# A change to a kernel

A Trainium2 kernel in Tile. Each change is traced through the code before it is run; then its result is given, and at the end why.

## The inputs

The reference program's inputs, by name, type and shape:

~~~text
x: float32 [625, 1024]
src: int32 [20000]
dst: int32 [20000]
edge_type_2: int32 [20000]
L0_gnn_ln_weight: float32 [1024]
L0_gnn_W_rel: float32 [2, 1024, 286]
L0_gnn_W_root: float32 [1024, 286]
L0_gnn_conv_bias: float32 [286]
L0_gnn_wo_weight: float32 [286, 1024]
L0_ffn_rW: float32 [1024, 8]
L0_ffn_rb: float32 [8]
L0_ffn_W1: float32 [8, 1024, 256]
L0_ffn_b1: float32 [8, 256]
L0_ffn_W2: float32 [8, 256, 1024]
L0_ffn_b2: float32 [8, 1024]
L0_ffn_sW1: float32 [2, 1024, 256]
L0_ffn_sb1: float32 [2, 256]
L0_ffn_sW2: float32 [2, 256, 1024]
L0_ffn_sb2: float32 [2, 1024]
~~~

## The kernel

This version passes the check below. Parts that the changes do not touch are left out, as marked.

~~~python
from contextlib import ExitStack
import concourse.bass as bass
import concourse.tile as tile
from concourse import mybir
from concourse._compat import with_exitstack
from concourse.masks import make_identity
F32 = mybir.dt.float32
F16 = mybir.dt.float16
BF16 = mybir.dt.bfloat16
F32R = mybir.dt.float32r
I32 = mybir.dt.int32
I16 = mybir.dt.int16
AF = mybir.ActivationFunctionType
ALU = mybir.AluOpType
AX = mybir.AxisListType
N = 625
D = 1024
E = 20000
R = 2
F = 286
H = 256
NE = 8
NS = 2
TP = 125
NT = N // TP
KD = D // 128
EP = 125
EC = E // EP
WD = 63
DB = 2
SH = 313
PACK = 4096
ROUND = 1.5 * 2.0**23
DEG = E // N
SLACK = 384
LOW = [max(0, (EP * c - SLACK) // DEG) for c in range(EC)]
SPAN = (EP - 1 + 2 * SLACK) // DEG + 2
GROUPS = (4,) * 4 + (8,) * 18
assert sum(GROUPS) == EC and LOW[-1] + SPAN >= N
QC = 32
NJ = 11
NH2 = 3
NM2 = NH2 + 1
NQ = NJ - NM2
YB = 1024
HS = 64
QS = 32
NM = 5
FK = 96
NFK = 3
HK = H // 128
LN_EPS = 1e-5
T5_EPS = 1e-6
# ... lines 54 to 77 left out
):
    nc = tc.nc
    const = ctx.enter_context(tc.tile_pool(name="const", bufs=1))
    big = ctx.enter_context(tc.tile_pool(name="big", bufs=1))
    small = ctx.enter_context(tc.tile_pool(name="small", bufs=3))
    rows = ctx.enter_context(tc.tile_pool(name="rows", bufs=3))
    wts = ctx.enter_context(tc.tile_pool(name="wts", bufs=2))
    psum = ctx.enter_context(tc.tile_pool(name="psum", bufs=1, space=bass.MemoryType.PSUM))
    def ps_acc(name):
        return psum.tile([128, 512], F32, tag="acc", name=name, bufs=5)
    def ps_mm(name):
        return psum.tile([128, 512], F32, tag="mm", name=name, bufs=3)
    def bcast_rows(v, parts):
        return bass.AP(tensor=v.tensor, offset=v.offset, ap=[[0, parts], [1, v.shape[0]]])
    src_i = const.tile([EP, EC], I32, name="src_i")
    dst_i = const.tile([EP, EC], I32, name="dst_i")
    ety_i = const.tile([EP, EC], I32, name="ety_i")
# ... lines 95 to 97 left out
    xh = big.tile([TP, NT, D], F32, name="xh")
    for t in range(NT):
        nc.sync.dma_start(xh[:, t, :], x[t * TP : (t + 1) * TP, :])
    NV = KD + (NS + NE) * HK
    vec = const.tile([NV, 128], F32, name="vec")
# ... lines 103 to 105 left out
    cb = const.tile([TP, F], F32, name="cb")
    nc.scalar.dma_start(cb, bcast_rows(conv_bias, TP))
    rb_t = const.tile([TP, NE], F32, name="rb_t")
    nc.scalar.dma_start(rb_t, bcast_rows(rb, TP))
    b2x = const.tile([NS + NE, D], F32, name="b2x")
    nc.scalar.dma_start(b2x[:NS], sb2)
    nc.scalar.dma_start(b2x[NS:], b2)
    rw_t = const.tile([128, KD, NE], F32, name="rw_t")
    nc.scalar.dma_start(rw_t, rW.rearrange("(k p) e -> p k e", p=128))
    gnn = ExitStack()
    gbig = gnn.enter_context(tc.tile_pool(name="gbig", bufs=1))
    oneh = gnn.enter_context(tc.tile_pool(name="oneh", bufs=5))
    grow = gnn.enter_context(tc.tile_pool(name="grow", bufs=2))
    wg = gbig.tile([128, KD, R + 1, F], F32, name="wg")
# ... lines 120 to 122 left out
    wo_t = gbig.tile([FK, NFK, D], F32, name="wo_t")
    FL = F - 2 * FK
# ... lines 125 to 128 left out
    def load_expert(i):
        w1 = wts.tile([128, KD, H], F32, tag="w1", name=f"w1_{i}")
        w2 = wts.tile([128, HK, D], F32, tag="w2", name=f"w2_{i}")
        nc.sync.dma_start(w1, experts[i][0].rearrange("(k p) h -> p k h", p=128))
        nc.sync.dma_start(w2, experts[i][1].rearrange("(k p) d -> p k d", p=128))
        loaded[i] = (w1, w2)
    KEYS = R * N
    iota = const.tile([128, KEYS], F16, name="iota")
    nc.gpsimd.iota(iota, pattern=[[1, KEYS]], base=0, channel_multiplier=0,
                   allow_small_or_imprecise_dtypes=True)
    ident = const.tile([128, 128], F32, name="ident")
    make_identity(nc, ident)
    lower = const.tile([TP, NE, NE], F32, name="lower")
# ... lines 142 to 144 left out
    srcf = const.tile([EP, EC], F32, name="srcf")
    nc.vector.tensor_copy(srcf, src_i)
    key = const.tile([EP, EC], F32, name="key")
    nc.vector.scalar_tensor_tensor(key, ety_i, float(N), dst_i, op0=ALU.mult, op1=ALU.add)
    def rsqrt(v, scale, eps, name):
        c = small.tile([TP, 4], F32, tag="rsq", name=name)
        nc.vector.tensor_scalar(c[:, 0:1], v, scale, eps, op0=ALU.mult, op1=ALU.add)
        nc.scalar.activation(c[:, 1:2], c[:, 0:1], AF.Sqrt)
        nc.vector.reciprocal(c[:, 2:3], c[:, 1:2])
        nc.vector.scalar_tensor_tensor(c[:, 3:4], c[:, 2:3], c[:, 0:1], c[:, 2:3],
                                       op0=ALU.mult, op1=ALU.mult)
        nc.vector.tensor_scalar(c[:, 3:4], c[:, 3:4], -0.5, 1.5, op0=ALU.mult, op1=ALU.add)
        r = small.tile([TP, 1], F32, tag="rsqo", name=name + "o")
        nc.vector.tensor_mul(r, c[:, 2:3], c[:, 3:4])
        return r
    def layernorm(row, h, name):
        st = small.tile([TP, 2, 6], F32, tag="st", name=name + "s")
        for s in range(2):
            nc.vector.bn_stats(st[:, s, :], row[:, s * 512 : (s + 1) * 512])
        mv = small.tile([TP, 2], F32, tag="mv", name=name + "m")
        nc.vector.bn_aggr(mv, st.rearrange("p a b -> p (a b)"))
        rstd = rsqrt(mv[:, 1:2], 1.0, LN_EPS, name + "r")
        nc.vector.tensor_scalar(h, row, mv[:, 0:1], rstd, op0=ALU.subtract, op1=ALU.mult)
    vT = const.tile([128, NV], F32, name="vT")
    def transpose_vec():
        p = ps_mm("p_vec")
        nc.tensor.transpose(p[:, :NV], vec, ident[:NV, :NV])
        nc.vector.tensor_copy(vT, p[:, :NV])
    hns = {}
    def norms(t):
        h = rows.tile([TP, D], F32, tag="h", name=f"h_{t}")
        layernorm(xh[:, t, :], h, f"ln1_{t}")
        hn = grow.tile([TP, D], F32, tag="hn", name=f"hn_{t}", bufs=1)
        ss = small.tile([TP, 1], F32, tag="ss", name=f"ss_{t}")
        nc.scalar.activation(hn, h, AF.Square, accum_out=ss)
        r2 = rsqrt(ss, 1.0 / D, T5_EPS, f"t5_{t}")
        nc.scalar.activation(hn, h, AF.Copy, scale=r2)
        nc.vector.tensor_add(xh[:, t, :], xh[:, t, :], h)
        hns[t] = hn
    nT = big.tile([128, KD, N], F32, tag="actT", name="nT")
# ... lines 185 to 197 left out
    CT = gbig.tile([128, NM, KEYS], F32, name="CT")
    PASSES = [(0, 418), (418, 418), (836, KEYS - 836)]
    def count_pass(i, between):
        c0, cn = PASSES[i]
        accs = [ps_acc(f"cnt_{i}_{m}") for m in range(NM)]
        for c in range(EC):
            oh_s = oneh.tile([EP, NM * 128], F16, tag="oh_s", name=f"ohs_{i}_{c}")
            nc.vector.tensor_scalar(oh_s, iota[:EP, : NM * 128], srcf[:, c : c + 1], None,
                                    op0=ALU.is_equal)
            oh_k = oneh.tile([EP, 418], F16, tag="oh_k", name=f"ohk_{i}_{c}")
# ... lines 208 to 218 left out
    P = gbig.tile([128, NM, R, F + 1], F32, name="P")
    nc.gpsimd.memset(P[:, :, :, F : F + 1], 1.0)
    agg = gbig.tile([TP, NT, F], F32, name="agg")
    rows_of = [min(128, N - 128 * m) for m in range(NM)]
    def project():
        for m in range(NM):
            n = rows_of[m]
            for r in range(R):
                p = ps_mm(f"p_rel_{m}_{r}")
                for k in range(KD):
                    nc.tensor.matmul(p[:n, :F], nT[:, k, m * 128 : m * 128 + n], wg[:, k, r, :],
                                     start=(k == 0), stop=(k == KD - 1))
                nc.scalar.copy(P[:n, m, r, :F], p[:n, :F])
        for d in range(NT):
            p = ps_mm(f"p_root_{d}")
            for k in range(KD):
                nc.tensor.matmul(p[:TP, :F], nT[:, k, d * TP : (d + 1) * TP], wg[:, k, R, :],
                                 start=(k == 0), stop=(k == KD - 1))
            nc.vector.tensor_add(agg[:, d, :], p[:TP, :F], cb)
    def aggregate(d, r):
        p = ps_mm(f"p_agg_{d}_{r}")
        at = r * N + d * TP
        for m in range(NM):
            n = rows_of[m]
            nc.tensor.matmul(p[:TP, : F + 1], CT[:n, m, at : at + TP], P[:n, m, r, :],
                             start=(m == 0), stop=(m == NM - 1))
        inv = small.tile([TP, 2], F32, tag="inv", name=f"inv_{d}_{r}")
        nc.vector.tensor_scalar(inv[:, 0:1], p[:TP, F : F + 1], 1.0, None, op0=ALU.max)
        nc.vector.reciprocal(inv[:, 1:2], inv[:, 0:1])
        nc.vector.scalar_tensor_tensor(agg[:, d, :], p[:TP, :F], inv[:, 1:2], agg[:, d, :],
                                       op0=ALU.mult, op1=ALU.add)
    els = {}
    def elu(d):
        z = agg[:, d, :]
        lo = grow.tile([TP, F], F32, tag="lo", name=f"lo_{d}")
        nc.vector.tensor_scalar(lo, z, 0.0, None, op0=ALU.min)
        nc.scalar.activation(lo, lo, AF.Exp)
        el = grow.tile([TP, NFK * FK], F32, tag="el", name=f"el_{d}", bufs=3)
        nc.vector.memset(el[:, F:], 0.0)
        nc.vector.tensor_scalar(el[:, :F], z, 0.0, None, op0=ALU.max)
        nc.vector.scalar_tensor_tensor(el[:, :F], lo, -1.0, el[:, :F], op0=ALU.add, op1=ALU.add)
        els[d] = el
    h2s = {}
    def output_proj(d):
# ... lines 263 to 266 left out
        eT = grow.tile([FK, NFK, TP], F32, tag="eT", name=f"eT_{d}")
        nc.scalar.copy(eT, pv)
        for s in range(2):
            cols = slice(s * 512, (s + 1) * 512)
            p = ps_acc(f"p_y_{d}_{s}")
            for k in range(NFK):
                n = FK if k < NFK - 1 else FL
                nc.tensor.matmul(p[:TP, :], eT[:n, k, :], wo_t[:n, k, cols],
                                 start=(k == 0), stop=(k == NFK - 1))
            nc.vector.tensor_add(xh[:, d, cols], xh[:, d, cols], p[:TP, :])
        h2 = rows.tile([TP, D], F32, tag="h", name=f"h2_{d}")
        layernorm(xh[:, d, :], h2, f"ln2_{d}")
        h2s[d] = h2
    def between0(c):
        t, at = divmod(c, EC // NT)
        if at == 8:
            norms(t)
        if at == 24:
            if t == 0:
                transpose_vec()
            to_columns(t, hns[t], nT, True)
# ... lines 288 to 293 left out
    h2T = big.tile([128, KD, N], F32, tag="actT", name="h2T")
    gates = const.tile([TP, NT, NE], F32, name="gates")
    def gate(d):
        p = ps_mm(f"p_gate_{d}")
        for k in range(KD):
            nc.tensor.matmul(p[:TP, :NE], h2T[:, k, d * TP : (d + 1) * TP], rw_t[:, k, :],
                             start=(k == 0), stop=(k == KD - 1))
        nc.vector.tensor_add(gates[:, d, :], p[:TP, :NE], rb_t)
# ... lines 302 to 310 left out
    hid = ctx.enter_context(tc.tile_pool(name="hid", bufs=2))
    for d in range(NT):
        gate(d)
    w = const.tile([TP, NT, NS + NE], F32, name="w")
    wT = const.tile([NS + NE, N], F32, name="wT")
    def route():
# ... lines 317 to 319 left out
        above = const.tile(full, F32, name="above")
        equal = const.tile(full, F32, name="equal")
# ... lines 322 to 325 left out
        sel = const.tile([TP, NT, NE], F32, name="sel")
        nc.vector.tensor_reduce(sel, above, axis=AX.X, op=ALU.add)
        nc.vector.tensor_scalar(sel, sel, 1.5, None, op0=ALU.is_lt)
        top = const.tile([TP, NT], F32, name="top")
        nc.vector.tensor_reduce(top, gates, axis=AX.X, op=ALU.max)
        ex = const.tile([TP, NT, NE], F32, name="ex")
# ... lines 332 to 335 left out
        tot = const.tile([TP, NT], F32, name="tot")
        nc.vector.tensor_reduce(tot, ex, axis=AX.X, op=ALU.add)
        inv = const.tile([TP, NT], F32, name="tot_inv")
        nc.vector.reciprocal(inv, tot)
        nc.vector.memset(w[:, :, :NS], 1.0 / NS)
        nc.vector.tensor_mul(w[:, :, NS:], ex, inv[:, :, None].to_broadcast(wide))
    def output_biases():
# ... lines 343 to 348 left out
        for d in range(NT):
            for s in range(2):
                cols = slice(s * 512, (s + 1) * 512)
                p = ps_acc(f"p_b2_{d}_{s}")
                nc.tensor.matmul(p[:TP, :], wT[:, d * TP : (d + 1) * TP], b2x[:, cols],
                                 start=True, stop=True)
                nc.vector.tensor_add(xh[:, d, cols], xh[:, d, cols], p[:TP, :])
    hTs = {}
    CUTS = ((0, 313), (313, N))
    def expert_in(i):
        w1, _ = loaded[i]
        hT = hid.tile([128, HK, N], F32, tag="hT", name=f"hT_{i}")
        for t in range(HK):
            b = KD + i * HK + t
            for a, z in CUTS:
                p = ps_mm(f"p_h_{i}_{t}_{a}")
                for k in range(KD):
                    nc.tensor.matmul(p[:, : z - a], w1[:, k, t * 128 : (t + 1) * 128],
                                     h2T[:, k, a:z], start=(k == 0), stop=(k == KD - 1))
                nc.scalar.activation(hT[:, t, a:z], p[:, : z - a], AF.Gelu, bias=vT[:, b : b + 1])
        hTs[i] = hT
    def expert_out(i, store):
        _, w2 = loaded[i]
        for d in range(NT):
            for s in range(2):
                cols = slice(s * 512, (s + 1) * 512)
                p = ps_acc(f"p_o_{i}_{d}_{s}")
                for k in range(HK):
                    nc.tensor.matmul(p[:TP, :], hTs[i][:, k, d * TP : (d + 1) * TP], w2[:, k, cols],
                                     start=(k == 0), stop=(k == HK - 1))
                nc.vector.scalar_tensor_tensor(xh[:, d, cols], p[:TP, :], w[:, d, i : i + 1],
                                               xh[:, d, cols], op0=ALU.mult, op1=ALU.add)
                if store:
                    nc.gpsimd.dma_start(out[d * TP : (d + 1) * TP, cols], xh[:, d, cols])
    for i in range(len(experts)):
        load_expert(i)
# ... lines 385 to 393 left out
def sparse_kernel(
    ctx: ExitStack,
    tc: tile.TileContext,
    flag,
# ... lines 398 to 417 left out
):
    nc = tc.nc
    def pool(stack, name, bufs=1, side="left", **kw):
        return stack.enter_context(tc.tile_pool(name=name, bufs=bufs, side=side,
                                                reuse_waits="tile", **kw))
    const = pool(ctx, "const")
    small = pool(ctx, "small", 3)
    banks_of = ExitStack()
    psum, nacc = [banks_of.enter_context(tc.tile_pool(name="psum", bufs=1, space=bass.MemoryType.PSUM))], [3]
    dram = ctx.enter_context(tc.tile_pool(name="dram", bufs=1, space=bass.MemoryType.DRAM))
    h2d = dram.tile([N, D], F32, name="h2d")
    x1d = dram.tile([N, D], F32, name="x1d")
    yt = dram.tile([2 * YB, D], F32, name="yt")
    def ps_acc(name):
        return psum[0].tile([128, 512], F32, tag="acc", name=name, bufs=nacc[0])
    def ps_mm(name):
        return psum[0].tile([128, 512], F32, tag="mm", name=name, bufs=3)
    def bcast_rows(v, parts):
        return bass.AP(tensor=v.tensor, offset=v.offset, ap=[[0, parts], [1, v.shape[0]]])
    gnn = ExitStack()
    gbig = pool(gnn, "gbig")
    gsum = pool(gnn, "gsum")
    rows = pool(gnn, "rows", NT)
    grow = pool(gnn, "grow", 2)
    cnts = ExitStack()
    cbig = pool(cnts, "cbig")
    crow = pool(cnts, "crow", 2)
    front = ExitStack()
    fbig = pool(front, "fbig", side="right")
    oneh = pool(front, "oneh", 5, side="right")
    PARTS = (slice(0, 112), slice(112, TP))
    hot = fbig.tile([128, 128], BF16, name="hot")
    nil = fbig.tile([1, 512], BF16, name="nil")
    nc.vector.memset(nil, 0.0)
    nc.vector.memset(hot, 1.0)
    EH = EC // 2
    rows_i = {}
    for name, v, eng in (("ety", edge_type, nc.sync), ("dst", dst, nc.scalar), ("src", src, nc.sync)):
        ti = (crow.tile([EH, 2 * EP], I32, tag="rest", name=f"{name}_i") if v is not src
              else grow.tile([EH, 2 * EP], I32, tag="lo", name=f"{name}_i"))
        eng.dma_start(ti, v.rearrange("(c p) -> c p", p=2 * EP))
        rows_i[name] = ti
    NV = KD + (NS + NE) * HK
    vec = fbig.tile([NV, 128], F32, name="vec")
    lnw = fbig.tile([KD, 128], F32, name="lnw")
    nc.scalar.dma_start(lnw, ln_w.rearrange("(k p) -> k p", p=128))
    xh = gsum.tile([128, NT, D], F32, name="xh")
    wg = fbig.tile([128, KD, R + 1, F], F32, name="wg")
    def load_x(t, n):
        nc.sync.dma_start(xh[:, t : t + n, :], bass.AP(tensor=x.tensor, offset=x.offset + t * TP * D,
                                                       ap=[[D, 128], [TP * D, n], [1, D]]))
    def load_w(r, w, *ks):
        for k in ks or (slice(0, KD),):
            nc.sync.dma_start(wg[:, k, r, :], w.rearrange("(k p) f -> p k f", p=128)[:, k])
# ... lines 472 to 476 left out
    for r in PARTS:
        nc.sync.dma_start(xh[r, NT - 1, :], x[(NT - 1) * TP + r.start : (NT - 1) * TP + r.stop, :])
    load_w(1, W_rel[1])
    load_w(R, W_root)
    low = fbig.tile([EH, 2, 2], F32, name="low")
    nc.gpsimd.iota(low[:, 0], pattern=[[EP, 2]], base=-SLACK, channel_multiplier=2 * EP,
                   allow_small_or_imprecise_dtypes=True)
    ident = const.tile([128, 128], F32, name="ident")
    make_identity(nc, ident)
    iota = fbig.tile([128, 128], F16, name="iota")
    nc.gpsimd.iota(iota, pattern=[[1, 128]], base=0, channel_multiplier=0,
                   allow_small_or_imprecise_dtypes=True)
    KR = 2 * SPAN
    onec = const.tile([128, 1], F32, name="onec")
    sixteenth = const.tile([TP, NT], F32, name="sixteenth")
    for t in range(NT):
        nc.gpsimd.memset(sixteenth[:, t : t + 1], 16.0 ** -t)
    mask = const.tile([TP, NT], I32, name="mask")
    for m in range(NT):
        nc.gpsimd.memset(mask[:, m : m + 1], 15 << 4 * m)
    lower = const.tile([TP, NE, NE], F32, name="lower")
    nc.gpsimd.iota(lower, pattern=[[1, NE], [-1, NE]], base=0, channel_multiplier=0,
                   allow_small_or_imprecise_dtypes=True)
    below = const.tile([TP, TP], F16, name="below")
    nc.gpsimd.iota(below, pattern=[[1, TP]], base=0, channel_multiplier=-1,
                   allow_small_or_imprecise_dtypes=True)
    it = const.tile([TP, 128], F16, name="it")
    nc.gpsimd.iota(it, pattern=[[1, 128]], base=0, channel_multiplier=0,
                   allow_small_or_imprecise_dtypes=True)
    tid = const.tile([TP, 2, NT], F16, name="tid")
# ... lines 507 to 509 left out
    kt = const.tile([1, 3, nt], F32, name="kt")
# ... lines 511 to 517 left out
    kq = const.tile([1, 4], F32, name="kq")
    nc.gpsimd.iota(kq, pattern=[[1, 4]], base=0, channel_multiplier=0, allow_small_or_imprecise_dtypes=True)
    nc.vector.memset(onec, 1.0)
    epsc = {}
    for i, eps in enumerate((LN_EPS, T5_EPS)):
        epsc[eps] = const.tile([TP, 1], F32, name=f"eps_{i}")
        nc.vector.memset(epsc[eps], eps)
    root = const.tile([TP, 1], F32, name="root")
    table = nc.scalar.activation(root, epsc[LN_EPS], AF.Sqrt)
    nc.gpsimd.memset(vec, 0.0)
    nc.gpsimd.dma_start(vec[KD : KD + NS * HK], sb1.rearrange("e (t p) -> (e t) p", p=128))
    nc.gpsimd.dma_start(vec[KD + NS * HK : NV], b1.rearrange("e (t p) -> (e t) p", p=128))
    cb = gbig.tile([TP, F], F32, name="cb")
    nc.sync.dma_start(cb, bcast_rows(conv_bias, TP))
    rb_t = const.tile([128, 2], F32, name="rb_t")
    nc.vector.memset(rb_t, 0.0)
# ... lines 534 to 536 left out
    join = const.tile([128, QC], F32, name="join")
# ... lines 538 to 540 left out
    bd = dram.tile([3, NS + NE, D], F32, name="bd")
# ... lines 542 to 545 left out
    b23 = const.tile([3 * QC, D], BF16, name="b23")
    def bias_parts():
        b2x = io.tile([3 * QC, D], F32, tag="io", name="b2x")
        nc.vector.memset(b2x, 0.0)
        for j in range(3):
            nc.gpsimd.dma_start(b2x[j * QC : j * QC + 3 * (NS + NE)], bd.rearrange("i e d -> (i e) d"))
        b2h = rt.tile([3 * QC, D], BF16, name="b2h")
        for j in range(3):
            with tc.issue_after(named.ins):
                nc.vector.tensor_copy(b2h, b2x)
            nc.scalar.copy(b23[j * QC : (j + 1) * QC], b2h[j * QC : (j + 1) * QC])
            if j < 2:
                nc.vector.tensor_sub(b2x, b2x, b2h)
    rw_t = const.tile([128, KD, QC], F32, name="rw_t")
    nc.vector.memset(rw_t[:, :, NE:], 0.0)
    nc.gpsimd.dma_start(rw_t[:, :, :NE], rW.rearrange("(k p) e -> p k e", p=128))
    wo_t = gbig.tile([128, 2, D], F32, name="wo_t")
    FL = F - QC
    nc.sync.dma_start(wo_t, wo[:256].rearrange("(t p) m -> p t m", p=128))
    agg = gbig.tile([128, NT, F], F32, name="agg")
    wo_4 = agg.rearrange("p t f -> p (t f)")[:, :D]
    nc.sync.dma_start(wo_4, bass.AP(tensor=wo.tensor, offset=wo.offset + FL * D,
                                    ap=[[0, 4], [D, QC], [1, D]]))
    wo_r = gbig.tile([128, D], F32R, name="wo_r")
    less = fbig.tile([128, 1], F32, name="less")
    for g in range(4):
        nc.gpsimd.memset(less[g * QC : (g + 1) * QC], -float(g % 2))
    def last_rows():
        with tc.issue_after(outs[-1].ins):
            nc.scalar.copy(wo_r, wo_4)
        nc.vector.scalar_tensor_tensor(wo_r, wo_r.bitcast(F32), less, wo_4, op0=ALU.mult, op1=ALU.add)
    zero = fbig.tile([128, 512], F32, name="zero")
# ... lines 578 to 580 left out
    SP_, KW_, VV_ = range(3)
    cols = fbig.tile([EP, 3, EC, 2], F16, name="cols")
    def edge_columns():
        rowf = crow.tile([EH, 2, 2 * EP], F32, tag="ct", name="rowf")
# ... lines 585 to 597 left out
    def key_columns(v, behind):
        with tc.issue_after(behind.ins):
            nc.scalar.copy(cols[:, KW_], pairs(v))
    def pairs(v):
        return v[:, :, None].to_broadcast([EP, EC, 2])
    def source_columns(v, behind):
        q = grow.tile([EP, 2, EC], F32, tag="el", name="q", bufs=3)
        with tc.issue_after(behind.ins):
            nc.vector.tensor_scalar(q[:, 0], v, -float(TP // 2), 1.0 / TP, op0=ALU.add, op1=ALU.mult)
        nc.vector.tensor_scalar(q[:, 1], q[:, 0], ROUND, -ROUND, op0=ALU.add, op1=ALU.add)
        nc.vector.scalar_tensor_tensor(cols[:, SP_], pairs(q[:, 1]), -float(TP), pairs(v),
                                       op0=ALU.mult, op1=ALU.add)
        nc.vector.tensor_scalar(cols[:, VV_].bitcast(I16), pairs(q[:, 1]), 4096.0, 7168.0,
                                op0=ALU.mult, op1=ALU.add)
    flagf = const.tile([1, 2], F32, name="flagf")
    deg = const.tile([TP, R * NT], F32, name="deg")
    def check():
        p = ps_mm("p_deg")
        nc.tensor.matmul(p[:1, : R * NT], onec[:TP], deg, start=True, stop=True)
        nc.vector.tensor_reduce(flagf[:, 0:1], p[:1, : R * NT], axis=AX.X, op=ALU.add)
        nc.vector.tensor_scalar(flagf[:, 0:1], flagf[:, 0:1], float(E), None, op0=ALU.not_equal)
    def rsqrt(v, eps, name, n=1):
        c = small.tile([TP, 4, NT], F32, tag="rsq", name=name)
        c = [c[:, i, :n] for i in range(4)]
        with ExitStack() as order:
            if n == 2:
                order.enter_context(tc.issue_after(second[1].ins))
            nc.scalar.activation(c[3], v, AF.Sqrt, bias=epsc[eps])
        nc.vector.reciprocal(c[0], c[3])
        nc.vector.scalar_tensor_tensor(c[1], v, eps, c[0], op0=ALU.add, op1=ALU.mult)
        nc.vector.scalar_tensor_tensor(c[2], c[1], -0.5, c[0], op0=ALU.mult, op1=ALU.mult)
        r = small.tile([TP, NT], F32, tag="rsqo", name=name + "o")[:, :n]
        nc.vector.scalar_tensor_tensor(r, c[2], 1.5, c[0], op0=ALU.add, op1=ALU.mult)
        return r
    def layernorm(row, h, name):
        st = small.tile([TP, 2, 6], F32, tag="st", name=name + "s")
        for s in range(2):
            nc.vector.bn_stats(st[:, s, :], row[:, s * 512 : (s + 1) * 512])
        mv = small.tile([TP, 2], F32, tag="mv", name=name + "m")
        nc.vector.bn_aggr(mv, st.rearrange("p a b -> p (a b)"))
        rstd = rsqrt(mv[:, 1:2], LN_EPS, name + "r")
        nc.vector.tensor_scalar(h, row, mv[:, 0:1], rstd, op0=ALU.subtract, op1=ALU.mult)
    vT = const.tile([128, NV], F32, name="vT")
    lT = const.tile([128, KD], F32, name="lT")
    def transpose_lnw():
        p = ps_mm("p_lnw")
        nc.tensor.transpose(p[:, :KD], lnw, ident[:KD, :KD])
        nc.scalar.copy(lT, p[:, :KD])
    def transpose_vec():
        p = ps_mm("p_vec")
        nc.tensor.transpose(p[:, :NV], vec, ident[:NV, :NV])
        nc.vector.tensor_copy(vT, p[:, :NV])
    hs = {}
    mv = const.tile([TP, NT, 2], F32, name="mv1")
    rstd = const.tile([TP, NT], F32, name="rstd")
    sc2 = const.tile([TP, 2, NT], F32, name="sc2")
    HALF = 576
    def spread(t, after):
        st = small.tile([TP, 2, 6], F32, tag="st", name=f"st_{t}")
        for s in range(2):
            with tc.issue_after(after.ins):
                nc.vector.bn_stats(st[:, s, :], xh[:TP, t, s * 512 : (s + 1) * 512])
        nc.vector.bn_aggr(mv[:, t, :], st.rearrange("p a b -> p (a b)"))
    def first_row():
        x0 = xh[:TP, 0, :]
        h = rows.tile([TP, D], F32, tag="h", name="h_0")
        part = fbig.tile([TP, 3], F32, name="part")
        with tc.issue_after(behind.ins):
            nc.vector.tensor_reduce(part[:, 0:1], x0[:, :HALF], axis=AX.X, op=ALU.add)
        with tc.issue_after(table.ins):
            nc.scalar.activation(h[:, HALF:], x0[:, HALF:], AF.Identity, accum_out=part[:, 1:2])
        last = nc.vector.tensor_scalar(part[:, 2:3], part[:, 0:1], part[:, 1:2], -1.0 / D, op0=ALU.add, op1=ALU.mult)
        moved = nc.scalar.activation(h[:, :384], x0[:, :384], AF.Identity, bias=part[:, 2:3])
        with tc.issue_after(last.ins):
            last = nc.vector.tensor_scalar(h[:, 384:], x0[:, 384:], part[:, 2:3], None, op0=ALU.add)
        hs[0] = h
        return last, moved
    def stats(t):
        spread(t, second[0] if t > 1 else first)
        neg = small.tile([TP, 1], F32, tag="neg", name=f"neg_{t}")
        last = nc.vector.tensor_scalar(neg, mv[:, t, 0:1], -1.0, None, op0=ALU.mult)
        h = rows.tile([TP, D], F32, tag="h", name=f"h_{t}")
        own, rest = (slice(0, 384), slice(384, D)) if t < 2 else (slice(0, D), None)
        with ExitStack() as order:
            if t == 1:
                order.enter_context(tc.issue_after(evicted[0].ins))
            moved = nc.scalar.activation(h[:, own], xh[:TP, t, own], AF.Identity, bias=neg)
        if rest:
            with tc.issue_after(last.ins):
                last = nc.vector.tensor_scalar(h[:, rest], xh[:TP, t, rest], neg, None, op0=ALU.add)
        if t == 1:
            second.extend((last, moved))
        hs[t] = h
        return last
    def scales(a, b):
        n = b - a
        var = mv[:, a:b, 1]
        nc.vector.tensor_copy(rstd[:, a:b], rsqrt(var, LN_EPS, f"ln1_{a}", n))
        ms = small.tile([TP, NT], F32, tag="ms", name=f"ms_{a}")
        nc.vector.tensor_mul(ms[:, :n], var, rstd[:, a:b])
        nc.vector.tensor_mul(ms[:, :n], ms[:, :n], rstd[:, a:b])
        r = rsqrt(ms[:, :n], T5_EPS, f"t5_{a}", n)
        nc.vector.tensor_mul(sc2[:, 0, a:b], r, rstd[:, a:b])
        nc.vector.tensor_mul(sc2[:, 1, a:b], sc2[:, 0, a:b], sixteenth[:, a:b])
    def add_h(t):
        nc.vector.scalar_tensor_tensor(xh[:TP, t, :], hs[t], rstd[:, t : t + 1], xh[:TP, t, :],
                                       op0=ALU.mult, op1=ALU.add)
    evicted, second = [], []
    nT = fbig.tile([128, KD, N], F32, name="nT")
    def to_columns(t, row, colT, scaled):
        for g in range(2):
# ... lines 709 to 716 left out
            elif scaled:
                for k in range(4):
                    a = nc.scalar.activation(o[:, k, :], pv[:, k, :], AF.Copy, scale=lT[:, k : k + 1])
            else:
                nc.scalar.copy(o, pv)
        if scaled and t == 0:
            evicted.extend((a, v))
    CT = cbig.tile([TP, NT, R * N], F32R, name="CT")
    outs = []
    def count_out(d, n, acc):
        xi = crow.tile([TP, R * WD], I32, tag="xi", name=f"xi_{d}")[:, : R * n]
        nc.scalar.activation(xi, acc[:, : R * n], AF.Copy, scale=256.0)
        five = [TP, NT, R * n]
        ct = crow.tile([TP, NT, R * WD], I32, tag="ct", name=f"ct_{d}")[:, :, : R * n]
        nc.vector.tensor_tensor(ct, xi[:, None, :].to_broadcast(five),
                                mask[:, :, None].to_broadcast(five), op=ALU.bitwise_and)
        for r in range(R):
            outs.append(nc.scalar.copy(CT[:, :, r * N + d : r * N + d + n],
                                       ct.rearrange("p t (d r) -> p t d r", r=R)[:, :, :, r]))
    def open_bank(b):
        acc = psum[0].tile([128, 512], F32, tag="cnt", name=f"cnt_{b}", bufs=2)
        nc.tensor.matmul(acc, nil[:, :128], nil, start=True, stop=False)
        return acc
    MAXG = max(GROUPS)
    ends = [R * TP * min(DB * (b + 1), NT) for b in range((NT + DB - 1) // DB)]
    made = {}
    def one_hots(c0, g):
        oh_s = oneh.tile([EP, MAXG, 128], F16, tag="oh_s", name=f"ohs_{c0}")
        oh_k = oneh.tile([EP, MAXG, KR], F16, tag="oh_k", name=f"ohk_{c0}")
        def both(what, n):
            return [EP, g, n // 2, 2], cols[:, what, c0 : c0 + g][:, :, None, :].to_broadcast([EP, g, n // 2, 2])
        def halves(v):
            return v.rearrange("p g (a b) -> p g a b", b=2)
        row = iota[:EP].rearrange("p (a b) -> p a b", b=2)
        shape, key = both(SP_, 128)
        os = halves(oh_s[:, :g, :])
        with ExitStack() as order:
            if c0 < 8:
                order.enter_context(tc.issue_after((second[0] if c0 else evicted[1]).ins))
            nc.vector.tensor_tensor(os, row[:, None].to_broadcast(shape), key, op=ALU.is_equal)
        last = nc.vector.tensor_tensor(os, os, both(VV_, 128)[1], op=ALU.mult)
        shape, key = both(KW_, KR)
        with tc.issue_after(last.ins):
            nc.vector.tensor_tensor(halves(oh_k[:, :g, :]), row[:, None, :SPAN].to_broadcast(shape), key,
                                    op=ALU.is_equal)
        return oh_s, oh_k, last
    def count_windows(between):
        accs = []
        c0 = 0
        for g in GROUPS:
            oh_s, oh_k = made.pop(c0) if c0 in made else one_hots(c0, g)[:2]
            for i in range(g):
                c = c0 + i
                a, z = R * LOW[c], R * min(LOW[c] + SPAN, N)
                for b, end in enumerate(ends):
                    base = ends[b - 1] if b else 0
                    f, t = max(a, base), min(z, end)
                    if f >= t:
                        continue
                    first = b == len(accs)
                    if first:
                        accs.append(opened.pop(b) if b in opened else open_bank(b))
                    last = c == EC - 1 or R * LOW[c + 1] >= end
                    nc.tensor.matmul(accs[b][:, f - base : t - base], oh_s[:, i, :], oh_k[:, i, f - a : t - a],
                                     start=False, stop=last)
                    if last:
                        for d in range(DB * b, min(DB * (b + 1), NT)):
                            for h in range(0, TP, WD):
                                count_out(d * TP + h, min(WD, TP - h), accs[b][:TP, R * (d * TP + h) - base :])
                between(c)
            c0 += g
    P = cbig.tile([TP, NT, R, 2, F + 2], F32R, name="P")
# ... lines 789 to 791 left out
    def project(i):
        r, m = divmod(i, NT)
        p = ps_acc(f"p_pr_{m}_{r}")
        for k in range(KD):
            nc.tensor.matmul(p[:TP, :F], nT[:, k, m * TP : (m + 1) * TP], wg[:, k, r, :],
                             start=(k == 0), stop=(k == KD - 1))
        if r < R:
            rest = crow.tile([TP, F], F32, tag="rest", name=f"rest_{m}_{r}")
            nc.scalar.activation(rest, p[:TP, :F], AF.Copy, scale=sc2[:, 1, m : m + 1])
            nc.scalar.copy(P[:, m, r, 0, :F], rest)
            nc.vector.tensor_sub(P[:, m, r, 1, :F], rest, P[:, m, r, 0, :F])
        else:
            nc.vector.scalar_tensor_tensor(agg[:TP, m, :], p[:TP, :F], sc2[:, 0, m : m + 1], cb,
                                           op0=ALU.mult, op1=ALU.add)
    def aggregate(d, r):
        p = (ps_acc if r and d in (1, 3, 4) else ps_mm)(f"p_agg_{d}_{r}")
        at = r * N + d * TP
        for m in range(NT):
            for i in range(2):
                nc.tensor.matmul(p[:TP, : F + 2], CT[:, m, at : at + TP], P[:, m, r, i],
                                 start=(m == 0 and i == 0), stop=(m == NT - 1 and i == 1))
        nc.scalar.copy(deg[:, R * d + r : R * d + r + 1], p[:TP, F : F + 1])
        inv = small.tile([TP, 2], F32, tag="inv", name=f"inv_{d}_{r}")
        nc.vector.tensor_scalar(inv[:, 0:1], p[:TP, F : F + 1], 1.0, None, op0=ALU.max)
        nc.vector.reciprocal(inv[:, 1:2], inv[:, 0:1])
        nc.vector.scalar_tensor_tensor(agg[:TP, d, :], p[:TP, :F], inv[:, 1:2], agg[:TP, d, :],
                                       op0=ALU.mult, op1=ALU.add)
    els = {}
    def elu(d):
        z = agg[:TP, d, :]
        lo = grow.tile([TP, F], F32, tag="lo", name=f"lo_{d}")
        nc.vector.tensor_scalar(lo, z, 0.0, None, op0=ALU.min)
        nc.scalar.activation(lo, lo, AF.Exp)
        el = grow.tile([TP, FL + 128], F32, tag="el", name=f"el_{d}", bufs=3)
        nc.vector.tensor_scalar(el[:, :F], z, 0.0, None, op0=ALU.max)
        nc.vector.scalar_tensor_tensor(el[:, :F], lo, -1.0, el[:, :F], op0=ALU.add, op1=ALU.add)
        nc.scalar.copy(el[:, F:].rearrange("p (g f) -> p g f", g=3),
                       el[:, FL:F][:, None, :].to_broadcast([TP, 3, QC]))
        els[d] = el
    eTs = {}
    def elu_columns(d):
        p = ps_mm(f"p_elT_{d}")
        pv = p[:, : 3 * TP].rearrange("p (k n) -> p k n", k=3)
        eT = grow.tile([128, 2, TP], F32, tag="eT", name=f"eT_{d}", bufs=NT - 1)
        eR = grow.tile([128, TP], F32R, tag="eR", name=f"eR_{d}", bufs=NT - 1)
        for k, a in enumerate((0, 128, FL)):
            nc.tensor.transpose(pv[:, k, :], els[d][:, a : a + 128], ident[:TP, :TP])
        nc.scalar.copy(eT, pv[:, :2])
        nc.scalar.copy(eR, pv[:, 2])
        nc.vector.tensor_sub(eR[64:], pv[64:, 2], eR[64:])
        eTs[d] = eT, eR
    h2s = {}
    def output_proj(d):
# ... lines 845 to 852 left out
        for s in range(2):
            at = slice(s * 512, (s + 1) * 512)
            nc.vector.tensor_add(xh[:TP, d, at], xh[:TP, d, at], ps[s][:TP, :])
        h2 = rows.tile([TP, D], F32, tag="h", name=f"h2_{d}")
        layernorm(xh[:TP, d, :], h2, f"ln2_{d}")
        h2s[d] = h2
        for g in PARTS:
            at = slice(d * TP + g.start, d * TP + g.stop)
            nc.gpsimd.dma_start(h2d[at, :], h2[g, :])
            nc.gpsimd.dma_start(x1d[at, :], xh[g, d, :])
    def warm(n):
        for _ in range(n):
            nc.tensor.matmul(scrap[:, :128], hot, hot, start=True, stop=True)
# ... lines 866 to 870 left out
    transpose_lnw()
    with tc.issue_after(turned[-1].ins):
        warm(16)
    last, moved = first_row()
    source_columns(sources, last)
    to_columns(0, hs[0], nT, True)
    key_columns(keys, evicted[0])
    after = {c: [] for c in range(EC)}
    def at(c, f, *args):
        after[c].append((f, args))
# ... lines 881 to 884 left out
    def clear():
        nc.gpsimd.memset(zero, 0.0)
        for a in range(2):
            to = bass.AP(tensor=yt.tensor, offset=yt.offset + (a * YB + 1) * D,
                         ap=[[NT * D, 128], [D // 2, 2 * NT], [1, D // 2]])
            nc.sync.dma_start(to, zero[:, None, :].to_broadcast([128, 2 * NT, D // 2]))
# ... lines 891 to 893 left out
    at(10, scales, 2, 4)
    at(14, scales, 4, NT)
    for i, c in enumerate((3, 12, 15, 20, 38, 56, 74, 90, 102, 112, 128, 144)):
        at(c, project, i + 1)
    def rows_of(d, *cs):
        for r, c in enumerate(cs):
            at(c, aggregate, d, r)
        at(cs[-1], elu, d)
        if d > 1:
            at(cs[-1], elu_columns, d - 2)
# ... lines 904 to 914 left out
    def between(c):
        for f, args in after[c]:
            if f is to_columns:
                args = (args[0], hs[args[0]], *args[2:])
            f(*args)
    oh_s, oh_k, first = one_hots(0, GROUPS[0])
# ... lines 921 to 923 left out
    scales(0, 2)
# ... lines 925 to 928 left out
    psum[0] = ctx.enter_context(tc.tile_pool(name="psum2", bufs=1, space=bass.MemoryType.PSUM, reuse_waits="tile"))
    nacc[0] = 5
    in_w = ExitStack()
    w1a = pool(in_w, "w1a", side="right").tile([128, NE, KD, H], F32, name="w1a")
    def load_w1(es):
        for e in es:
            nc.sync.dma_start(w1a[:, e], W1[e].rearrange("(k p) h -> p k h", p=128))
    load_w1(range(2))
    sh_in = ExitStack()
    for s in range(NT + 2):
        if s == 0:
# ... lines 940 to 945 left out
            sw1 = shi.tile([128, NS, KD, H], F32, name="sw1")
# ... lines 947 to 949 left out
            h2T = shi.tile([128, KD, N], F32, name="h2T")
# ... lines 951 to 961 left out
    w2a = pool(ctx, "w2a").tile([128, NE, HK, D], F32, name="w2a")
    for e in range(NE):
        nc.sync.dma_start(w2a[:, e], W2[e].rearrange("(k p) d -> p k d", p=128))
    CUTS = ((0, 313), (313, N))
    gT = rt.tile([128, 2, TP], F32, name="gT")
    gates = const.tile([TP, NT, NE], F32, name="gates")
# ... lines 968 to 970 left out
        for at in range(2):
# ... lines 972 to 984 left out
    w = const.tile([TP, NT, NS + NE], F32, name="w")
    wT = hid.tile([3 * QC, N], BF16, name="wT")
    sel = const.tile([TP, NT, NE], F16, name="sel")
    wide = [TP, NT, NE]
    def route():
# ... lines 990 to 993 left out
        above = rt.tile(full, F32, name="above")
        equal = rt.tile(full, F32, name="equal")
# ... lines 996 to 999 left out
        cnt = const.tile(wide, F32, name="cnt")
        nc.vector.tensor_reduce(cnt, above, axis=AX.X, op=ALU.add)
        nc.vector.tensor_scalar(sel, cnt, 1.5, None, op0=ALU.is_lt)
        top = const.tile([TP, NT], F32, name="top")
        nc.vector.tensor_reduce(top, gates, axis=AX.X, op=ALU.max)
        ex = const.tile(wide, F32, name="ex")
# ... lines 1006 to 1008 left out
        tot = const.tile([TP, NT], F32, name="tot")
        nc.vector.tensor_reduce(tot, ex, axis=AX.X, op=ALU.add)
        inv = const.tile([TP, NT], F32, name="tot_inv")
        nc.vector.reciprocal(inv, tot)
        nc.vector.memset(w[:, :, :NS], 1.0)
        nc.vector.tensor_mul(w[:, :, NS:], ex, inv[:, :, None].to_broadcast(wide))
    shT = hid.tile([128, NS, HK, N], F32, name="shT")
    def shared_in(i, t):
        b = KD + i * HK + t
        for a, z in CUTS:
            p = ps_acc(f"p_sh_{i}_{t}_{a}")
            for k in range(KD):
                nc.tensor.matmul(p[:, : z - a], sw1[:, i, k, t * 128 : (t + 1) * 128],
                                 h2T[:, k, a:z], start=(k == 0), stop=(k == KD - 1))
            nc.scalar.activation(shT[:, i, t, a:z], p[:, : z - a], AF.Gelu, bias=vT[:, b : b + 1])
    wab = const.tile([TP, 2, NT], F32, name="wab")
    tok = const.tile([128, NJ], I32, name="tok")
    row = const.tile([128, NJ], I32, name="row")
    ej = const.tile([1, nt + 4], I32, name="ej")
    def slots():
        nc.vector.tensor_scalar(below, below, 0.0, None, op0=ALU.is_gt)
        ones = const.tile([TP, TP], F16, name="ones")
# ... lines 1031 to 1043 left out
        ti = const.tile([TP, 4, NE], I32, name="ti")
# ... lines 1045 to 1048 left out
        sc = const.tile([TP, 4, 3, 2 * NE], F32, name="sc")
# ... lines 1050 to 1056 left out
        sh = const.tile([TP, 2], I32, name="sh")
        nc.vector.tensor_scalar(sh[:, 0:1], end_h[:, NE - 1 :], 1.0, None, op0=ALU.add)
        nc.vector.tensor_scalar(sh[:, 1:2], sh[:, 0:1], 1, None, op0=ALU.arith_shift_right)
        taken = const.tile([TP, 2], F32, name="taken")
        nc.vector.tensor_copy(taken[:, 0:1], sh[:, 1:2])
        nc.vector.tensor_scalar(taken[:, 1:2], taken[:, 0:1], -128.0, float(NJ * 128), op0=ALU.mult, op1=ALU.add)
        own = const.tile([TP, 5, NE], F32, name="own")
# ... lines 1064 to 1071 left out
        pos = const.tile(wide, F32, name="pos")
        nc.vector.tensor_tensor(pos, rank, own[:, 2][:, None, :].to_broadcast(wide), op=ALU.add)
        for i in range(2):
            inside = const.tile(wide, F32, name=f"inside_{i}")
# ... lines 1076 to 1078 left out
        gone = const.tile(wide, F32, name="gone")
# ... lines 1080 to 1082 left out
        m = const.tile([TP, 2, NT, NE], F32, name="m")
        nc.vector.scalar_tensor_tensor(m[:, 0], pos, -4096.0, sel, op0=ALU.add, op1=ALU.mult)
        nc.vector.tensor_mul(m[:, 1], pos, sel)
        ab = const.tile([TP, 2, NT], F32, name="ab")
# ... lines 1087 to 1093 left out
        full = const.tile([TP, 2, NT], I32, name="full")
        nc.vector.tensor_copy(full, ab)
        col = const.tile([TP, 2, NT], I32, name="col")
        nc.vector.tensor_scalar(col, full, 7, None, op0=ALU.arith_shift_right)
        nc.vector.tensor_scalar(full, full, 127, None, op0=ALU.bitwise_and)
        over = const.tile([TP, 5], F32, name="over")
# ... lines 1100 to 1106 left out
        pc = const.tile([TP, 2, 2, NT], F16, name="pc")
        nc.vector.tensor_copy(pc[:, 0], full)
        nc.vector.tensor_copy(pc[:, 1], col)
        oh = rt.tile([TP, 2, NT, 128], F16, name="oh")
        oj = const.tile([TP, 2, NT, NJ], F16, name="oj")
# ... lines 1112 to 1123 left out
        t = rt.tile([128, 2, NJ], F32, name="t")
# ... lines 1125 to 1129 left out
        for at in (0, NH2):
            k = kt[:, 0, at : at + NH2]
            nc.vector.tensor_tensor(k, k, taken[:1, 0:1].to_broadcast([1, NH2]), op=ALU.subtract)
        ge = const.tile([1, 2, nt, NE], F32, name="ge")
        es = const.tile([1, 2 * nt], F32, name="es")
# ... lines 1135 to 1142 left out
        gq = const.tile([1, 4, NE], F32, name="gq")
# ... lines 1144 to 1150 left out
    def weights_T():
        nc.vector.tensor_scalar(w[:, :, NS:], w[:, :, NS:], float(NS), None, op0=ALU.mult)
        NW_ = NS + NE
        part = rt.tile([TP, NT, 3 * QC], F32, name="part")
        nc.vector.memset(part, 0.0)
        near = const.tile([TP, NT, NW_], BF16, name="near")
# ... lines 1157 to 1178 left out
    hjT = mid.tile([128, NJ, HK, 128], F32, name="hjT")
    xts = ExitStack()
    xt = pool(xts, "xt", 2, side="right")
    _, e_of = nc.values_load_multi_w_load_instructions(
        ej, engines=[mybir.EngineType.PE, mybir.EngineType.Activation], min_val=0, max_val=NE - 1,
        skip_runtime_bounds_check_because="a count of eight ends at most, cut to seven")
    def parts(j):
        if j < NH2:
            return (0, HS, e_of[j]), (HS, 128, e_of[NH2 + j])
        if j < NM2:
            return [(QS * i, QS * (i + 1), e_of[nt + i]) for i in range(4)]
        return ((0, 128, e_of[NH2 + j - 1]),)
    xsT, p_hs, w1m = {}, {}, {}
    def fetch(j):
        xs = io.tile([128, D], F32, tag="io", name=f"xs_{j}")
# ... lines 1194 to 1196 left out
        t_ = xt.tile([128, KD, 128], F32, tag="xsT", name=f"xsT_{j}")
# ... lines 1198 to 1209 left out
        for jj, a, e in copies.get(j, ()):
            w1m[jj, a] = xt.tile([128, 1, KD, H], F32, tag="w1m", bufs=3, name=f"w1m_{jj}_{a}")
            with tc.issue_after(copied.ins):
                for k in range(0, KD, 2):
                    nc.scalar.copy(w1m[jj, a][:, :, k : k + 2], w1a[:, bass.ds(e, 1), k : k + 2])
    def expert_in(j):
        p = ps_mm(f"p_h_{j}")
        for k in range(KD):
            for a, b, e in parts(j):
                nc.tensor.matmul(p[a:b, :H], xsT[j][:, k, a:b],
                                 w1m[j, a][:, 0, k, :] if a else w1a[:, bass.ds(e, 1), k, :],
                                 start=(k == 0), stop=(k == KD - 1))
        h = xt.tile([128, H], F32, tag="hj", name=f"hj_{j}")
        nc.vector.tensor_copy(h, p[:, :H])
        p_hs[j] = h
    bT = vT[:, KD + NS * HK :].rearrange("p (e t) -> p e t", t=HK)
    def expert_mid(j):
        p = ps_mm(f"p_hT_{j}")
        for t in range(HK):
            nc.tensor.transpose(p[:, t * 128 : (t + 1) * 128], p_hs[j][:, t * 128 : (t + 1) * 128], ident)
        for t in range(HK):
            for a, b, e in parts(j):
                nc.scalar.activation(hjT[:, j, t, a:b], p[:, t * 128 + a : t * 128 + b], AF.Gelu,
                                     bias=bT[:, bass.ds(e, 1), t])
    whole = range(NM2, NJ)
    tiles = (*whole[:3], 0, whole[3], 1, whole[4], 2, *whole[5:], NH2)
# ... lines 1236 to 1248 left out
    sw2 = late.tile([128, NS, HK, D], F32, name="sw2")
    for i in range(NS):
        nc.sync.dma_start(sw2[:, i], sW2[i].rearrange("(k p) d -> p k d", p=128))
    x1 = late.tile([TP, NT, D], F32, name="x1")
# ... lines 1253 to 1255 left out
    ORDER = (*whole[:3], *range(NM2), *whole[3:])
    w2m = {}
    for j in ORDER:
        for a, _, e in parts(j)[1:]:
            for k in range(HK):
                w2m[j, a, k] = gat.tile([128, D], F32, tag="y", name=f"w2m_{j}_{a}_{k}")
                nc.scalar.copy(w2m[j, a, k][:, None, :], w2a[:, bass.ds(e, 1), k, :])
    sent = []
    for n, j in enumerate(ORDER):
        y = gat.tile([128, D], F32, tag="y", name=f"ys_{j}")
# ... lines 1266 to 1283 left out
    for d in range(NT):
        for a in range(2):
            at = a * YB + 1 + d * TP
            gs[d, a] = gat.tile([128, D], F32, tag="y", name=f"g_{d}_{a}")
            nc.sync.dma_start(gs[d, a], yt[at : at + 128, :])
    LATE = 2
    added = []
    def add(*args):
        with ExitStack() as order:
            if added:
                order.enter_context(tc.issue_after(added[-1].ins))
            added.append(nc.vector.scalar_tensor_tensor(*args, op0=ALU.mult, op1=ALU.add))
    def add_experts(d):
        for a in range(2):
            add(x1[:, d, :], gs[d, a][:TP], wab[:, a, d : d + 1], x1[:, d, :])
    def store(d, at):
        for g, eng in zip(PARTS, (nc.sync, nc.scalar)):
            eng.dma_start(out[d * TP + g.start : d * TP + g.stop, at], x1[g, d, at])
# ... lines 1302 to 1307 left out
        for at in ((0, 512), (512, D)) if d < NT - 1 else ((0, 512), (512, 768), (768, D)):
# ... lines 1309 to 1325 left out
def gnn_ffn_kernel(tc, *args):
    nc = tc.nc
    with tc.tile_pool(name="flags", bufs=1) as flags:
        flag = flags.tile([1, 1], I32, name="flag")
        sparse_kernel(tc, flag, *args)
        off = nc.values_load(flag, min_val=0, max_val=EC * 4 + 1)
        with tc.If(off > 0):
            dense_kernel(tc, *args)
_INS = [
# ... lines 1335 to 1338 left out
_OUTS = [((N, D), "float32")]
def kernel(**inputs):
# ... lines 1341 to 1347 left out
    for name in _INS:
        a = _np.ascontiguousarray(inputs[name])
        arrays[f"in_{name}_dram"] = a
        args.append(nc.dram_tensor(f"in_{name}_dram", a.shape, _mybir.dt.from_np(a.dtype), kind="ExternalInput").ap())
    for i, (shape, dtype) in enumerate(_OUTS):
        dt = _mybir.dt.from_np(_np.dtype(dtype))
        args.append(nc.dram_tensor(f"out_{i}_dram", shape, dt, kind="ExternalOutput").ap())
# ... lines 1355 to 1359 left out
~~~

## The check

Each version is built for the chip and then run in the instruction-level simulator with its race detector on. The run must end, and the outputs must be finite and agree with the reference within bounds. A version can fail by a data race, a semaphore race, a deadlock, NaN or inf, wrong values, a read of memory that it has not written, or a refusal by the build. The simulator fills memory that was never written with NaN and refuses most reads of bytes that still belong to an earlier tile. Tile gives a tile its slot at its first write; tiles of one tag take their slots in the order in which the code first writes them, while other ready work may be reordered; a deadlock over slots is found when the kernel is built. The race detector takes semaphore waits and drains, with what follows from them, as order. Queue order serves between TensorE's matmuls and transposes, except in the row-tile case below; on another engine it does not order a compute instruction's write after an earlier compute instruction's read, whatever the distance. It also counts as data races, when nothing orders them, two engines on one PSUM bank and 32-partition quadrant, reads included; two matmuls from different row tiles of one tiling mode into one bank and quadrant; and two Pool instructions in which different Q7 cores both read or both write the same 16 partitions, the cores being counted from each operand's start partition. A wait on an engine's compute instruction covers its earlier compute instructions. Most reads of SBUF or PSUM bytes last written under another tensor's name are refused, padding included.

## Change 1, to the kernel above

~~~diff
--- before.py
+++ after.py
@@ -619,10 +619,7 @@
     def rsqrt(v, eps, name, n=1):
         c = small.tile([TP, 4, NT], F32, tag="rsq", name=name)
         c = [c[:, i, :n] for i in range(4)]
-        with ExitStack() as order:
-            if n == 2:
-                order.enter_context(tc.issue_after(second[1].ins))
-            nc.scalar.activation(c[3], v, AF.Sqrt, bias=epsc[eps])
+        nc.scalar.activation(c[3], v, AF.Sqrt, bias=epsc[eps])
         nc.vector.reciprocal(c[0], c[3])
         nc.vector.scalar_tensor_tensor(c[1], v, eps, c[0], op0=ALU.add, op1=ALU.mult)
         nc.vector.scalar_tensor_tensor(c[2], c[1], -0.5, c[0], op0=ALU.mult, op1=ALU.mult)
@@ -649,8 +646,7 @@
         nc.vector.tensor_copy(vT, p[:, :NV])
     hs = {}
     mv = const.tile([TP, NT, 2], F32, name="mv1")
-    rstd = const.tile([TP, NT], F32, name="rstd")
-    sc2 = const.tile([TP, 2, NT], F32, name="sc2")
+    scale = const.tile([TP, 3, NT], F32, name="scale")
     HALF = 576
     def spread(t, after):
         st = small.tile([TP, 2, 6], F32, tag="st", name=f"st_{t}")
@@ -691,16 +687,20 @@
         return last
     def scales(a, b):
         n = b - a
-        var = mv[:, a:b, 1]
-        nc.vector.tensor_copy(rstd[:, a:b], rsqrt(var, LN_EPS, f"ln1_{a}", n))
-        ms = small.tile([TP, NT], F32, tag="ms", name=f"ms_{a}")
-        nc.vector.tensor_mul(ms[:, :n], var, rstd[:, a:b])
-        nc.vector.tensor_mul(ms[:, :n], ms[:, :n], rstd[:, a:b])
-        r = rsqrt(ms[:, :n], T5_EPS, f"t5_{a}", n)
-        nc.vector.tensor_mul(sc2[:, 0, a:b], r, rstd[:, a:b])
-        nc.vector.tensor_mul(sc2[:, 1, a:b], sc2[:, 0, a:b], sixteenth[:, a:b])
+        v = fbig.tile([TP, 2, NT], F32, name=f"ms_{a}")[:, :, :n]
+        c = fbig.tile([TP, 4, 2, NT], F32, name=f"roots_{a}")
+        c = [c[:, i, :, :n] for i in range(4)]
+        nc.vector.tensor_scalar(v[:, 0], mv[:, a:b, 1], LN_EPS, None, op0=ALU.add)
+        nc.vector.tensor_scalar(v[:, 1], mv[:, a:b, 1], 1.0 + T5_EPS, LN_EPS * T5_EPS, op0=ALU.mult, op1=ALU.add)
+        with tc.issue_after(second[1].ins):
+            nc.scalar.activation(c[3], v, AF.Sqrt)
+        nc.vector.reciprocal(c[0], c[3])
+        nc.vector.tensor_mul(c[1], v, c[0])
+        nc.vector.scalar_tensor_tensor(c[2], c[1], -0.5, c[0], op0=ALU.mult, op1=ALU.mult)
+        nc.vector.scalar_tensor_tensor(scale[:, :2, a:b], c[2], 1.5, c[0], op0=ALU.add, op1=ALU.mult)
+        nc.vector.tensor_mul(scale[:, 2, a:b], scale[:, 1, a:b], sixteenth[:, a:b])
     def add_h(t):
-        nc.vector.scalar_tensor_tensor(xh[:TP, t, :], hs[t], rstd[:, t : t + 1], xh[:TP, t, :],
+        nc.vector.scalar_tensor_tensor(xh[:TP, t, :], hs[t], scale[:, 0, t : t + 1], xh[:TP, t, :],
                                        op0=ALU.mult, op1=ALU.add)
     evicted, second = [], []
     nT = fbig.tile([128, KD, N], F32, name="nT")
@@ -797,11 +797,11 @@
                              start=(k == 0), stop=(k == KD - 1))
         if r < R:
             rest = crow.tile([TP, F], F32, tag="rest", name=f"rest_{m}_{r}")
-            nc.scalar.activation(rest, p[:TP, :F], AF.Copy, scale=sc2[:, 1, m : m + 1])
+            nc.scalar.activation(rest, p[:TP, :F], AF.Copy, scale=scale[:, 2, m : m + 1])
             nc.scalar.copy(P[:, m, r, 0, :F], rest)
             nc.vector.tensor_sub(P[:, m, r, 1, :F], rest, P[:, m, r, 0, :F])
         else:
-            nc.vector.scalar_tensor_tensor(agg[:TP, m, :], p[:TP, :F], sc2[:, 0, m : m + 1], cb,
+            nc.vector.scalar_tensor_tensor(agg[:TP, m, :], p[:TP, :F], scale[:, 1, m : m + 1], cb,
                                            op0=ALU.mult, op1=ALU.add)
     def aggregate(d, r):
         p = (ps_acc if r and d in (1, 3, 4) else ps_mm)(f"p_agg_{d}_{r}")
@@ -891,8 +891,7 @@
     at(50, clear)
     at(100, last_rows)
     at(30, transpose_vec)
-    at(10, scales, 2, 4)
-    at(14, scales, 4, NT)
+    at(16, scales, 2, NT)
     for i, c in enumerate((3, 12, 15, 20, 38, 56, 74, 90, 102, 112, 128, 144)):
         at(c, project, i + 1)
     def rows_of(d, *cs):
~~~

### Trace

1. The hunks, in order.
- `rsqrt`: the `if n == 2` ordering on `second[1].ins` goes; the Sqrt with `bias=epsc[eps]` stays, on tag `rsq`.
- `rstd` [TP, NT] and `sc2` [TP, 2, NT] become one const tile `scale` [125, 3, 5] F32.
- `scales(a, b)`: two `rsqrt` calls become one chain over `v` [125, 2, n] and `roots` [125, 4, 2, 5] in `fbig`. Tag `ms` of `small` is no longer used here. `add_h` reads `scale[:, 0, t]`.
- `project`: the rest copy reads `scale[:, 2, m]`; the root branch reads `scale[:, 1, m]`.
- Schedule: `at(10, scales, 2, 4)` and `at(14, scales, 4, NT)` become `at(16, scales, 2, NT)`. No PSUM tile or semaphore is named.

2. `rsqrt` callers. The remaining printed caller is `layernorm`, with `mv[:, 1:2]` and n = 1, so `c[3]` is [125, 1]. The removed branch applied only at n = 2, which only `scales` passed. Nothing is lost here, as `scales` carries its own `issue_after`.

3. Is the algebra the same? The old value 0 is s = (var + 1e-5)^-1/2. The old value 1 is s · (var·s² + 1e-6)^-1/2, which equals (var + 1e-6·(var + 1e-5))^-1/2. That is (var·(1 + 1e-6) + 1e-11)^-1/2, exactly the line with `1.0 + T5_EPS, LN_EPS * T5_EPS`. The correction step is c1 = v·c0, c2 = -0.5·c1·c0, result (c2 + 1.5)·c0, a Newton step on 1/sqrt(v). In fp32, 1 + 1e-6 rounds to a neighbour about 1e-6 above one, harmless. The values agree.

4. Shapes and engines. For (0, 2), n = 2: `v` is [125, 2, 2], each `c[i]` is [125, 2, 2] with steps 5 and 1, and `scale[:, :2, 0:2]` is [125, 2, 2]. For (2, 5), n = 3 gives [125, 2, 3] throughout. Both rows of `v` are written by the two `tensor_scalar` lines before the Sqrt. `c[3]` is written before `reciprocal`, `c[0]` before the multiply, and `c[1]` before `c[2]`. All operands are SBUF F32 starting at partition 0, legal on VectorE and ScalarE, and none starts in a different quadrant. The Sqrt without a bias tile reads nothing new from the kernel's own tiles.

5. Space and slots. `v` is 40 bytes and `roots` 160 bytes per partition, per call. If the two calls' tiles share a slot, the first call's readers end with its `scale` writes, which wait on nothing from the second call. If not, growth is a few hundred bytes before padding. No cycle appears.

6. Is `second[1]` filled? `stats(1)` extends `second`, and the call `scales(0, 2)` follows lines 921 to 923, left out. The old call also had n = 2 and read `second[1]` at the same place, so the list had two entries there. By c = 16 it still has them. The edge runs from an earlier ScalarE instruction to a later one, so there is no backward edge.

7. Who writes each column of `scale` before its reader? `scales(0, 2)` is called before the windows and writes columns 0 and 1 of all three rows. The only other printed call is `at(16, scales, 2, NT)`, for columns 2 to 4.

8. The readers by position. `enumerate((3, 12, 15, 20, 38, ...))` with `at(c, project, i + 1)` gives:
- c = 3: `project(1)`, `divmod(1, 5)` = (0, 1): reads `scale[:, 2, 1:2]`, written.
- c = 12: `project(2)`, (0, 2): reads `scale[:, 2, 2:3]`.
- c = 15: `project(3)`, (0, 3): reads `scale[:, 2, 3:4]`.
- c = 20: `project(4)`, (0, 4): reads column 4.
- c = 144: `project(12)`, (2, 2): root branch, reads `scale[:, 1, 2:3]`, after c = 16.

9. Does the walk really go c = 12 before c = 16? `count_windows` takes groups of 4 at c0 = 0, 4, 8, 12 and then 8 at 16. Inside, `c = c0 + i` and `between(c)` runs after each c. So `between(12)` traces `project(2)`, `between(15)` traces `project(3)`, and `between(16)` traces `scales(2, 5)`. Formerly c = 10 came before 12, and c = 14 before 20. The new position 16 falls behind two of the readers.

10. Could reordering repair that? Dependencies are taken from the traced order. At c = 12 the read of column 2 has no earlier writer, so it gets no read-after-write edge to the later `scales`. The later write instead becomes a write after that read and must wait for it. The schedule therefore cannot put the write first.

11. What do the bytes hold? `scale` is a bufs=1 tile in `const`, entered first and open throughout, with its slot given at the first write, in `scales(0, 2)`. Only columns 0 and 1 were written. Columns 2 and 3 of row 2 were never written, so they are NaN in the simulator. `nc.scalar.activation(rest, p[:TP, :F], AF.Copy, scale=scale[:, 2, m : m + 1])` reads them as pointer scalar for m = 2, then m = 3. Left on, it would fill `rest`, then `P[:, 2, 0]`, and through `aggregate` the sums. The unwritten read comes ahead of any such result.

12. Other readers. `add_h` reads `scale[:, 0, t]`; its schedule is in lines left out, so its order is not settled. Line 709 to 716 of `to_columns` is partly left out; the printed scale there is `lT`. `project` at c = 20 and later comes after the write and is in order.

13. Weighing. Algebra, shapes, space and the ScalarE ordering hold. The one fault is certain on every schedule: `project(2)` at c = 12 reads a column whose only writer is traced at c = 16, and `project(3)` at c = 15 repeats it. The forecast is a read of memory never written, met first at `project(2)`. NaN downstream is its consequence, less likely to be the first report. No ordering race arises, since the later write waits on the read.

Verdict before the run: it reads memory that it has not written, or goes out of bounds (chance of passing: 3 in 100).

### Result

The version read memory that it had not written, or went out of bounds.

~~~text
RuntimeError: Attempt to read data for sbuf tensor scale_212 (id: 47) accessed memory that's uninitialized
~~~

## Trying a fix

Steps 7 to 11 found this. The message names `scale_212`, the tile `scale`, whose columns 2 and 3 are read before `at(16, scales, 2, NT)`. A repair must write them before c = 12; splitting the call again also keeps the old arrival time for column 4.

~~~diff
--- before.py
+++ after.py
@@ -892,5 +892,6 @@
     at(100, last_rows)
     at(30, transpose_vec)
-    at(16, scales, 2, NT)
+    at(10, scales, 2, 4)
+    at(14, scales, 4, NT)
     for i, c in enumerate((3, 12, 15, 20, 38, 56, 74, 90, 102, 112, 128, 144)):
         at(c, project, i + 1)
~~~

Columns 2 and 3 are now written at c = 10, before c = 12 and c = 15, and column 4 at c = 14, before c = 20. These are the old times, so `mv` should be filled and any left-out `add_h` is served. The merged square-root chain stays. The new risk is a third pair of `fbig` tiles, 200 bytes per partition before padding, in an SBUF whose spare room is not printed; that is small beside the other tiles. Chance of passing: 90 in 100.

The patched version passed the check.

The pass confirms the cure and that the third pair of `fbig` tiles fits; the patched version was not run on a chip. The square-root chain stays merged, but the single later call is split again. "A repair must write them before c = 12" is too strong: in the printed lines column 3 is first read at c = 15, and moving `project(2)` and `project(3)` behind c = 16 is another place, untried. That `mv` is filled in time rested on left-out lines.

## Why change 1 failed

The rule comes from the code and the stated check: bytes must be written before they are read. Dependencies follow traced order, so a write traced later waits for the read instead of supplying it. Before the change the calls at c = 10 and c = 14 stood ahead of the readers at 12, 15 and 20.

On a chip (not run) the projection rows would be scaled by whatever bytes lay there, so the result would be wrong there too, not merely objected to by the checker.

The trace in hindsight. The forecast was right, for the true cause. Steps 8 and 9 decided it and hold; steps 10 and 11 followed it to the unwritten read and hold too. Step 6 rested on left-out lines; the failing run was built and got as far as the read, so `second` had its two entries at `scales(0, 2)`. Step 12 left the order of `add_h` open; the message names no reader, so the failing run alone does not settle it, but the patched version passes, so with the calls at c = 10 and 14 its reads find written columns. Whether they would with the call at c = 16 stays open.

To carry over. When deferred calls on a numbered schedule are merged or moved, list each reader's position and the column it reads, and check that the call writing that column is traced earlier.
